# A change to a kernel

A Trainium2 kernel in raw Bass. Each change is traced through the code before it is run; then its result is given, and at the end why.

## The inputs

From the reference program:

~~~python
kernel_name = 'mk_seq_preln_d1_jaxref_r2_4bee9c'
~~~

The reference program's inputs, by name, type and shape:

~~~text
L0_attn_x: float32 [8, 1024, 512]
L0_attn_in_proj_w: float32 [2048, 512]
L0_attn_conv_w: float32 [1024, 1, 4]
L0_attn_conv_b: float32 [1024]
L0_attn_x_proj_w: float32 [33, 1024]
L0_attn_dt_w: float32 [1024, 1]
L0_attn_dt_b: float32 [1024]
L0_attn_A_log: float32 [16]
L0_attn_D_param: float32 [1024]
L0_attn_out_proj_w: float32 [512, 1024]
L0_ffn_rhs: float32 [512, 512]
~~~

## The kernel

This version passes the check below. Parts that the changes do not touch are left out, as marked.

~~~python
from contextlib import ExitStack
import numpy as np
import concourse.bass as bass
from concourse import mybir
F32 = mybir.dt.float32
BF16 = mybir.dt.bfloat16
I32 = mybir.dt.int32
ALU = mybir.AluOpType
ACT = mybir.ActivationFunctionType
AX = mybir.AxisListType
P = 128
BATCH, SEQ, D = 8, 1024, 512
DI = 1024
NS = 16
TAPS = 4
KD, KI = D // P, DI // P
HALF = 512
# ... lines 18 to 21 left out
NPROJ = 2 * NS + 1
NH = NS + 1
GATE_ROW = 16 * KI
# ... lines 25 to 31 stand in the diff
JOIN = 2.0 ** -5
_HALF_WIDTH = JOIN / (1.0 + 0.75 ** 0.5)
_A = 0.5 - 6.0 * _HALF_WIDTH ** 2 / 16.0
# ... lines 35 to 38 left out
NORM_DVE = ("stats", "mean_var", "var_eps", "square", "refine", "rstd", "xn")
NORM_ACT = ("log", "guess", "xnT")
NORM_PE = ("xnT",)
# ... lines 42 to 49 stand in the diff
END_ACT = ("yT0", "yT1", "log", "guess", "q_rounded", "q", "qT")
END_PE = ("hT", "yT0", "yT1", "flag", "attn", "qT", "ffn")
class Tile:
    def __init__(self, p, parity):
        self.p, self.parity = p, parity
        self.n = 2 * p + parity
    def shift(self, by):
        q = self.parity + by
        p = self.p + q // 2
# ... lines 59 to 74 stand in the diff
    return (tile, slot - by) if slot >= by else (tile.shift(-1), NS - by + slot)
def mamba_block(nc, x, w_in, conv_w, conv_b, w_x, dt_w, dt_b, a_log, d_skip, w_out, rhs_t, out):
    with ExitStack() as ctx:
        def sb(name, shape, dt=F32):
            return ctx.enter_context(nc.sbuf_tensor(name, shape, dt))
        def ps(name, shape, dt=F32):
            return ctx.enter_context(nc.psum_tensor(name, shape, dt))
        def sem(name):
            return ctx.enter_context(nc.semaphore(name))
        win = sb("win", [P, KD, 2 * DI])
# ... lines 85 to 88 left out
        dtw = sb("dtw", [P, DI])
        dtb = sb("dtb", [P, DI])
        dskip = sb("dskip", [P, DI])
        neg_a = sb("neg_a", [P, NS])
        pos_a = sb("pos_a", [P, NS])
        limit = sb("limit", [P, NS])
        ident = sb("ident", [P, P])
        ident_bf = sb("ident_bf", [P, P], BF16)
        tri_before = sb("tri_before", [P, P])
        tri_upto = sb("tri_upto", [P, P])
        ones = sb("ones", [P, P])
        not_last = sb("not_last", [P, 1])
        last_marks = sb("last_marks", [P, NS])
        keep = sb("keep", [P, PAIRS])
        rq = sb("rq", [P, KD, D], BF16)
# ... lines 104 to 111 stand in the diff
        nsmall = sb("nsmall", [P, 5])
        xn = sb("xn", [P, D])
        xnT = [sb(f"xnT{i}", [P, KD, P]) for i in range(2)]
        xi = sb("xi", [P, DI])
# ... lines 116 to 119 left out
        proj = sb("proj", [P, NPROJ])
        clast = sb("clast", [P, NS])
        gate = [sb(f"gate{i}", [P, DI]) for i in range(2)]
        crow = [sb(f"crow{i}", [P, NS]) for i in range(2)]
        brow = [sb(f"brow{i}", [P, NS]) for i in range(2)]
# ... lines 125 to 135 stand in the diff
        term = [sb(f"term{i}", [P, DI]) for i in range(2)]
        acc = [sb(f"acc{i}", [P, DI]) for i in range(2)]
        hrows = [sb(f"hrows{i}", [32 + NS, DI]) for i in range(2)]
        hend = [hrows[i][0:NS, :] for i in range(2)]
        hmain = [hrows[i][32:32 + NS, :] for i in range(2)]
        hfirst = sb("hfirst", [P, DI])
# ... lines 142 to 147 left out
        x2 = sb("x2", [P, D])
# ... lines 149 to 167 left out
        cum = [ps(f"cum{i}", [P, DI]) for i in range(2)]
        state = ps("state", [P, DI])
        fbank = ps("fbank", [P, HALF])
        ebank = ps("ebank", [P, HALF])
# ... lines 172 to 184 left out
        front_dve = sem("front_dve")
        front_act = sem("front_act")
        front_pe = sem("front_pe")
        front_pool = sem("front_pool")
        end_dve = sem("end_dve")
        end_act = sem("end_act")
        end_pe = sem("end_pe")
# ... lines 192 to 199 stand in the diff
        source_ready = sem("source_ready")
        state_ready = sem("state_ready")
        term_ready = sem("term_ready")
# ... lines 203 to 228 left out
        def stand(eng):
            eng.sem_inc(stood, 1)
# ... lines 231 to 346 left out
        def _(pool):
            nc.gpsimd.memset(flag[:, :], 0)
            nc.gpsimd.memset(ones[:, :], 1.0)
            nc.gpsimd.memset(ident[:, :], 0.0)
# ... lines 351 to 357 stand in the diff
            for h in hrows:
                nc.gpsimd.memset(h[:, :], 0.0)
            nc.gpsimd.memset(keep[:, :], 1.0).then_inc(consts_pool, 1)
# ... lines 361 to 364 left out
            nc.gpsimd.affine_select(out=tri_before[:, :], in_=ones[:, :], compare_op=ALU.is_gt, fill=0.0, base=0,
                                    pattern=[[1, P]], channel_multiplier=-1)
            nc.gpsimd.affine_select(out=tri_upto[:, :], in_=ones[:, :], compare_op=ALU.is_ge, fill=0.0, base=0,
# ... lines 368 to 374 left out
            def skip(t):
                earlier = t.shift(-2)
                pool.wait_ge(front_act, at(FRONT_ACT, t, "xc1"))
                if earlier is not None:
                    pool.wait_ge(end_dve, at(END_DVE, earlier, "gate"))
                pool.wait_ge(front_dve, at(FRONT_DVE, t, "poly"))
                stand(pool)
                nc.gpsimd.tensor_tensor(acc[t.parity][:, :], xc[:, :], dskip[:, :], ALU.mult).then_inc(front_pool, 1)
            def limit_step(t, s):
                if s == 0 and t.shift(-1) is None:
                    pool.wait_ge(limit_ready, 2)
                if s == 0:
                    pool.wait_ge(front_dve, at(FRONT_DVE, t, "delta"))
                user, old = before(t, s, 2)
                if user is not None:
                    pool.wait_ge(cum_ready, slot_at(user, old))
                if s == 2:
                    pool.wait_ge(abar_ready, t.n + 1)
# ... lines 393 to 407 stand in the diff
                    if isinstance(t.n, int) and t.n == TILES - 1:
                        pool.wait_ge(step_ready, slot_at(t, NS - 1))
                    else:
                        pool.wait_ge(front_dve, at(FRONT_DVE, t.shift(1), "delta"))
                        pool.wait_ge(step_ready, slot_at(t.shift(1), 3))
                    stand(pool)
                    nc.gpsimd.memset(hcarry, 0.0).then_inc(carry_cleared, 1)
                    pool.wait_ge(carry_cleared, t.n + 1)
                    pool.wait_ge(added, slot_at(t, NS - 1))
                    for s in range(1, NS):
# ... lines 418 to 420 left out
                        stand(pool)
# ... lines 422 to 426 left out
                    stand(pool)
                    nc.gpsimd.tensor_tensor(hmain[t.parity], hmain[t.parity], hcarry, ALU.add).then_inc(carry_merged, 1)
# ... lines 429 to 434 left out
                    pool.sem_inc(carry_merged, 1)
            def start():
                t = Tile(0, 0)
# ... lines 438 to 446 stand in the diff
                if s == 0:
                    if prev2 is not None:
                        pool.wait_ge(end_dve, at(END_DVE, prev2, "inv"))
                elif s == 1:
                    pool.wait_ge(carry_in, t.n + 1)
                elif s == 3 and prev2 is not None:
                    pool.wait_ge(end_dve, at(END_DVE, prev2, "out"))
                elif s == 4 and prev is not None:
                    pool.wait_ge(end_dve, at(END_DVE, prev, "fixg"))
                elif s == 8 and more2:
                    pool.wait_ge(norm_dve, at(NORM_DVE, t.shift(2), "var_eps"))
                elif s == 15 and prev is not None:
                    pool.wait_ge(end_dve, at(END_DVE, prev, "rstd"))
                elif s in AFTER_FRONT and more:
                    pool.wait_ge(front_dve, at(FRONT_DVE, nxt, AFTER_FRONT[s]))
                else:
                    pool.wait_ge(source_ready, slot_at(t, s))
            def body(t, more, more2):
# ... lines 465 to 478 stand in the diff
                        if s == 14:
                            skip(nxt)
            whole(pool, start, body, finish)
        @block.scalar
        def _(act):
# ... lines 484 to 486 left out
            nc.scalar.activation(ln_join, ln_join, ACT.Ln, bias=above)
            nc.scalar.activation(pos_a[:, :], neg_a[:, :], ACT.Exp).then_inc(consts_act, 1)
            for k in range(KD):
                act.wait_ge(consts_pe, k + 1)
                nc.scalar.activation(rq[:, k, :], fbank[:, 0:D // 2].bitcast(BF16), ACT.Copy).then_inc(consts_act, 1)
            act.wait_ge(consts_pe, KD + 1)
            nc.scalar.activation(rscale[:, :], ebank[:, :], ACT.Copy).then_inc(consts_act, 1)
            def guess_rstd(t, small, s, steps):
# ... lines 495 to 497 left out
                nc.scalar.activation(small[:, 2:3], small[:, 1:2], ACT.Exp, scale=-0.5).then_inc(s[1], 1)
            def norm_guess(t):
                guess_rstd(t, nsmall, (norm_dve, norm_act), (NORM_DVE, NORM_ACT))
            def norm_xnT(t):
                earlier = t.shift(-2)
                act.wait_ge(norm_pe, at(NORM_PE, t, "xnT"))
                if earlier is not None:
                    act.wait_ge(front_pe, at(FRONT_PE, earlier, "z1"))
                nc.scalar.activation(xnT[t.parity][:, :, :], eblocks4, ACT.Copy).then_inc(norm_act, 1)
            def evacuate(t, name, dst, src=None, func=ACT.Copy):
                act.wait_ge(front_pe, at(FRONT_PE, t, name))
                src = fbank[:, :] if src is None else src
                nc.scalar.activation(dst, src, func).then_inc(front_act, 1)
# ... lines 511 to 524 left out
            def front_tap3(t, h):
# ... lines 526 to 533 left out
                for k in range(4 * h, 4 * h + 4):
                    last = nc.scalar.activation(conv[:, k, :], xiT[:, k, tap:tap + P], ACT.Identity, bias=cb[:, k:k + 1],
                                                scale=cw[:, k, tap:tap + 1])
# ... lines 537 to 546 left out
            def front_xcT(t):
# ... lines 548 to 553 left out
                nc.scalar.activation(xcT[:, :, :], conv[:, :, :], ACT.Silu).then_inc(front_act, 1)
            def front_proj(t):
                prev = t.shift(-1)
                if prev is not None:
                    act.wait_ge(front_dve, at(FRONT_DVE, prev, "dt_lin"))
                evacuate(t, "proj", proj[:, :], fbank[:, 0:NPROJ])
            def front_abs(t):
                act.wait_ge(front_dve, at(FRONT_DVE, t, "dt_lin"))
                nc.scalar.activation(dt_y[:, :], dt_lin, ACT.Abs).then_inc(front_act, 1)
            def front_exp(t):
                act.wait_ge(front_act, at(FRONT_ACT, t, "abs"))
                nc.scalar.activation(dt_y[:, :], dt_y[:, :], ACT.Exp, scale=-1.0).then_inc(front_act, 1)
            def front_over(t):
                act.wait_ge(front_act, at(FRONT_ACT, t, "exp"))
                nc.scalar.activation(dt_over, dt_y[:, :], ACT.Relu, bias=below).then_inc(front_act, 1)
            def front_log(t):
                act.wait_ge(front_act, at(FRONT_ACT, t, "over"))
                nc.scalar.activation(dt_over, dt_over, ACT.Ln, bias=above).then_inc(front_act, 1)
            def front_square(t):
                earlier = t.shift(-2)
                act.wait_ge(front_dve, at(FRONT_DVE, t, "under"))
                if earlier is not None:
                    act.wait_ge(end_dve, at(END_DVE, earlier, "gate"))
                nc.scalar.activation(acc[t.parity][:, :], dt_y[:, :], ACT.Square, bias=square_bias, scale=SQUARE_SCALE)\
                    .then_inc(front_act, 1)
            def front_xc(t, h):
                act.wait_ge(front_dve, at(FRONT_DVE, t, "halo_out"))
                evacuate(t, f"xc{h}", xc[:, h * HALF:(h + 1) * HALF])
            def front_ct(t):
                earlier = t.shift(-2)
                if earlier is not None:
# ... lines 585 to 595 stand in the diff
                nc.scalar.activation(abar, step[0][:, :], ACT.Exp, scale=neg_a[:, 0:1]).then_inc(abar_ready, 1)
            def end_yT(t, h):
                act.wait_ge(end_pe, at(END_PE, t, f"yT{h}"))
                nc.scalar.activation(ygT[:, 4 * h:4 * h + 4, :], ebank[:, :].rearrange("p (k t) -> p k t", t=P),
                                     ACT.Copy).then_inc(end_act, 1)
            def end_guess(t):
                guess_rstd(t, esmall, (end_dve, end_act), (END_DVE, END_ACT))
            def end_q(t):
                act.wait_ge(end_dve, at(END_DVE, t, "inv"))
                nc.scalar.activation(xn2, xn2, ACT.Identity, bias=round_up, scale=esmall[:, 7:8]).then_inc(end_act, 1)
                act.wait_ge(end_act, at(END_ACT, t, "q_rounded"))
                nc.scalar.activation(q_bf[:, :], xn2, ACT.Identity, bias=round_back).then_inc(end_act, 1)
            def end_qT(t):
                act.wait_ge(end_pe, at(END_PE, t, "qT"))
                nc.scalar.activation(qT[:, :, :], ebank[:, 0:D // 2].bitcast(BF16).rearrange("p (k t) -> p k t", t=P),
                                     ACT.Copy).then_inc(end_act, 1)
            def decays(t, s):
                act.wait_ge(cum_ready, slot_at(t, s))
                user, old = before(t, s, 4)
# ... lines 615 to 635 stand in the diff
                        act.wait_ge(carry_sums, carry_at(t, s))
                        nc.scalar.activation(carried[:, :], state[:, :], ACT.Exp).then_inc(carry_decays, 1)
                with act.Else():
                    skip_carries(act, t, carry_decays)
            def start():
# ... lines 641 to 655 left out
                front_exp(t)
                front_over(t)
                front_xc(t, 1)
# ... lines 659 to 673 stand in the diff
                prev, nxt = t.shift(-1), t.shift(1)
                prev2 = prev.shift(-1) if prev is not None else None
                for s in range(NS):
                    ahead, slot = (t, s + 2) if s + 2 < NS else (nxt, s + 2 - NS)
                    if s == 0 and prev2 is not None:
                        end_q(prev2)
                    if more:
                        if s == 10:
                            front_exp(nxt)
                        if s == 11:
                            front_square(nxt)
# ... lines 685 to 693 stand in the diff
                        if s == 0:
                            front_xi(nxt, 0)
                        if s == 2:
# ... lines 697 to 704 left out
                            front_log(nxt)
                    if prev is not None:
                        if s in (4, 5):
# ... lines 708 to 715 stand in the diff
                        norm_guess(t.shift(2))
                    if more:
                        if s in (3, 4):
# ... lines 719 to 728 left out
                    if more:
                        if s == 9:
                            front_abs(nxt)
                        if s == 10:
# ... lines 733 to 741 stand in the diff
                        norm_xnT(t.shift(2))
            def end(t):
                end_q(t.shift(-1))
                finish(t)
                end_qT(t.shift(-1))
# ... lines 747 to 750 left out
                end_qT(t)
            whole(act, start, body, end)
        @block.tensor
        def _(pe):
            pe.wait_ge(consts_pool, 3)
            pe.wait_ge(consts_dve, 6)
            for k in range(KD):
# ... lines 758 to 760 left out
                for j in range(KD):
                    last = nc.tensor.transpose(turned[:, j * P:(j + 1) * P], rq_rows[:, j, k * P:(k + 1) * P], ident_bf[:, :])
                last.then_inc(consts_pe, 1)
            for j in range(KD):
                pe.wait_ge(consts_dve, 7 + j)
                last = nc.tensor.matmul(ebank[:, j * P:(j + 1) * P], ones[:, :], rdiags[j], start=True, stop=True)
            last.then_inc(consts_pe, 1)
            pe.wait_ge(consts_act, KD + 2)
            def front_free(t, name):
                k = FRONT_PE.index(name)
                if k > 0:
                    pe.wait_ge(front_act, at(FRONT_ACT, t, FRONT_PE[k - 1]))
                elif t.shift(-1) is not None:
                    pe.wait_ge(front_act, at(FRONT_ACT, t.shift(-1), "ct"))
            def turn4(src, bank=fbank):
                for j in range(4):
# ... lines 777 to 786 stand in the diff
                    pe.wait_ge(norm_act, at(NORM_ACT, t, "xnT"))
                    front_free(t, name)
                for k in (2 * part, 2 * part + 1):
                    last = nc.tensor.matmul(fbank[:, :], xnT[t.parity][:, k, :], win[:, k, col:col + HALF],
                                            start=(k == 0), stop=(k == KD - 1))
                if part == 1:
                    last.then_inc(front_pe, 1)
            def front_xiT(t, h):
                front_free(t, f"xiT{h}")
                turn4(lambda j: xi[:, (4 * h + j) * P:(4 * h + j + 1) * P]).then_inc(front_pe, 1)
            def front_proj(t):
                pe.wait_ge(front_act, at(FRONT_ACT, t, "xcT"))
                front_free(t, "proj")
                for k in range(KI):
                    last = nc.tensor.matmul(fbank[:, 0:NPROJ], xcT[:, k, :], wx[:, k, :], start=(k == 0), stop=(k == KI - 1))
                last.then_inc(front_pe, 1)
            def front_xc(t, h):
                front_free(t, f"xc{h}")
                turn4(lambda j: xcT[:, 4 * h + j, :]).then_inc(front_pe, 1)
            def front_ct(t):
                front_free(t, "ct")
# ... lines 808 to 822 stand in the diff
            def end_free(t, name):
                k = END_PE.index(name)
                tile = t if k > 0 else t.shift(-1)
# ... lines 826 to 828 left out
            def end_hT(t):
# ... lines 830 to 833 left out
                stand(pe)
                for k in range(KI):
                    last = nc.tensor.matmul(ends[:, k, :], hend[t.parity][:, k * P:(k + 1) * P], ct[t.parity][:, 1, P - NH:],
                                            start=True, stop=True)
                last.then_inc(end_pe, 1)
            def end_flag(t):
                end_free(t, "flag")
                nc.tensor.matmul(ebank[0:1, 0:1], hm[:, 0:1], ones[:, 0:1], start=True, stop=True).then_inc(end_pe, 1)
            def end_yT(t, h):
                pe.wait_ge(end_dve, at(END_DVE, t, "gate"))
                end_free(t, f"yT{h}")
                for j in range(4):
                    last = nc.tensor.transpose(ebank[:, j * P:(j + 1) * P], yg[:, (4 * h + j) * P:(4 * h + j + 1) * P], ident[:, :])
                last.then_inc(end_pe, 1)
            def end_attn(t, part):
                if part == 0:
                    pe.wait_ge(end_dve, at(END_DVE, t, "fixed"))
                    end_free(t, "attn")
                for k in (2 * part, 2 * part + 1):
# ... lines 853 to 863 stand in the diff
                for j in range(KD):
                    last = nc.tensor.transpose(turned[:, j * P:(j + 1) * P], q_bf[:, j * P:(j + 1) * P], ident_bf[:, :])
                last.then_inc(end_pe, 1)
            def end_ffn(t):
                end_free(t, "ffn")
                for k in range(KD):
                    last = nc.tensor.matmul(ebank[:, :], qT[:, k, :], rq[:, k, :], start=(k == 0), stop=(k == KD - 1))
                last.then_inc(end_pe, 1)
            def cumulate(t, s):
                pe.wait_ge(step_ready, slot_at(t, s))
                user, old = before(t, s, 2)
                if user is not None:
                    pe.wait_ge(source_ready, slot_at(user, old))
                for h in range(2):
                    cols = slice(h * HALF, (h + 1) * HALF)
# ... lines 879 to 891 stand in the diff
                with pe.If(other_carries(pe, t)):
                    pe.wait_ge(term_ready, slot_at(t, NS - 1))
                    stand(pe)
                    for s in range(1, NS):
                        pe.wait_ge(carry_logs, carry_at(t, s))
                        for cols in halves:
                            last = nc.tensor.matmul(state[:, cols], tri_upto[:, :], carried[:, cols], start=True, stop=True)
                        last.then_inc(carry_sums, 1)
                        pe.wait_ge(carry_decays, carry_at(t, s))
                        for cols in halves:
                            last = nc.tensor.matmul(state[:, cols], csel[:, :], hend[t.parity][:, cols], start=True, stop=True)
                        last.then_inc(carry_products, 1)
# ... lines 904 to 907 left out
            def start():
                t = Tile(0, 0)
                norm_xnT(t)
                for h in range(2):
                    front_in(t, f"xi{h}", h * HALF, 0)
                    front_in(t, f"xi{h}", h * HALF, 1)
                front_xiT(t, 0)
                front_xiT(t, 1)
                front_in(t, "z0", DI, 0)
                front_in(t, "z0", DI, 1)
                front_proj(t)
                front_xc(t, 0)
# ... lines 920 to 927 stand in the diff
                cumulate(t, 0)
                cumulate(t, 1)
            def body(t, more, more2):
                prev, nxt = t.shift(-1), t.shift(1)
                prev2 = prev.shift(-1) if prev is not None else None
                for s in range(NS):
                    if s + 2 < NS:
                        cumulate(t, s + 2)
                    elif more:
# ... lines 937 to 939 left out
                    if more:
                        if s == 0:
                            front_in(nxt, "xi0", 0, 1)
                        if s in (1, 2):
                            front_in(nxt, "xi1", HALF, s - 1)
                        if s in (3, 4):
# ... lines 946 to 952 stand in the diff
                        if s == 3:
                            end_hT(prev)
                        if s in (4, 5):
# ... lines 956 to 960 left out
                    if more:
                        if s in (5, 6):
                            front_in(nxt, "z0", DI, s - 5)
                        if s == 8:
                            front_proj(nxt)
                        if s in (9, 10):
# ... lines 967 to 975 stand in the diff
                        end_attn(prev, s - 8)
                    if more2 and s == 15:
                        front_in(t.shift(2), "xi0", 0, 0)
# ... lines 979 to 981 left out
            def end(t):
                finish(t)
                end_qT(t.shift(-1))
# ... lines 985 to 995 left out
        def _(dve):
# ... lines 997 to 1006 left out
            for k in range(KD):
                last = nc.vector.tensor_scalar(rhs_sb[:, k, :], rhs_sb[:, k, :], rinv[:, k:k + 1], ROUND, ALU.mult, ALU.add)
# ... lines 1009 to 1050 left out
            def front_tap(t, tap, h):
# ... lines 1052 to 1054 left out
                for k in range(4 * h, 4 * h + 4):
                    last = nc.vector.scalar_tensor_tensor(out=conv[:, k, :], in0=xiT[:, k, tap:tap + P],
# ... lines 1057 to 1062 left out
            def front_rows(t):
                prev, earlier = t.shift(-1), t.shift(-2)
                dve.wait_ge(front_act, at(FRONT_ACT, t, "proj"))
                if earlier is not None:
                    dve.wait_ge(term_ready, slot_at(earlier, NS - 1))
                if prev is not None:
                    dve.wait_ge(front_pe, at(FRONT_PE, prev, "ct"))
                nc.vector.tensor_copy(brow[t.parity][:, :], proj[:, 1:1 + NS]).then_inc(front_dve, 1)
                last_row = ident[:, P - 1:P]
                c = proj[:, 1 + NS:NPROJ]
                nc.vector.scalar_tensor_tensor(out=crow[t.parity][:, :], in0=c, scalar=not_last[:, :],
                                               in1=last_row.to_broadcast([P, NS]), op0=ALU.mult, op1=ALU.add).then_inc(front_dve, 1)
                nc.vector.scalar_tensor_tensor(out=clast[:, :], in0=c, scalar=last_row, in1=last_marks[:, :],
                                               op0=ALU.mult, op1=ALU.add).then_inc(front_dve, 1)
            def front_dt(t):
                dve.wait_ge(front_act, at(FRONT_ACT, t, "xcT"))
                nc.vector.scalar_tensor_tensor(out=dt_lin, in0=dtw[:, :], scalar=proj[:, 0:1], in1=dtb[:, :],
                                               op0=ALU.mult, op1=ALU.add).then_inc(front_dve, 1)
            def front_under(t):
                dve.wait_ge(front_act, at(FRONT_ACT, t, "over"))
                nc.vector.tensor_scalar(dt_y[:, :], dt_y[:, :], JOIN, None, ALU.min).then_inc(front_dve, 1)
            def front_log1p(t):
                dve.wait_ge(front_act, at(FRONT_ACT, t, "square"))
                done(nc.vector.scalar_tensor_tensor(out=dt_y[:, :], in0=acc[t.parity][:, :], scalar=SQUARE_ADD, in1=dt_y[:, :],
                                                    op0=ALU.add, op1=ALU.mult), front_dve, at(FRONT_DVE, t, "poly"))
                dve.wait_ge(front_act, at(FRONT_ACT, t, "ln"))
                nc.vector.scalar_tensor_tensor(out=dt_y[:, :], in0=dt_over, scalar=ln_join, in1=dt_y[:, :], op0=ALU.subtract,
                                               op1=ALU.add).then_inc(front_dve, 1)
            def front_delta(t):
                earlier = t.shift(-2)
# ... lines 1093 to 1099 stand in the diff
            def front_dx(t):
                earlier = t.shift(-2)
                dve.wait_ge(front_act, at(FRONT_ACT, t, "xc1"))
                dve.wait_ge(front_dve, at(FRONT_DVE, t, "delta"))
                if earlier is not None:
                    dve.wait_ge(source_ready, slot_at(earlier, NS - 1))
                nc.vector.tensor_tensor(dx[t.parity][:, :], delta[t.parity][:, :], xc[:, :], ALU.mult).then_inc(front_dve, 1)
            def carry_first(t):
# ... lines 1108 to 1110 left out
                nc.vector.scalar_tensor_tensor(out=abar, in0=abar, scalar=keep[:, bass.ds(t.p, 1)], in1=hfirst[:, :],
                                               op0=ALU.mult, op1=ALU.mult).then_inc(carry_in, 1)
            def end_gate(t):
                dve.wait_ge(added, slot_at(t, NS - 1))
                dve.wait_ge(carry_added, carry_at(t))
                dve.wait_ge(gate_ready, t.n + 1)
                nc.vector.tensor_tensor(yg, acc[t.parity][:, :], gate[t.parity][:, :], ALU.mult).then_inc(end_dve, 1)
            def end_h(t):
                dve.wait_ge(end_pe, at(END_PE, t, "hT"))
                dve.wait_ge(gate_row_loaded, GATE_ROW * (t.n + 1))
                nc.vector.tensor_reduce(hm[:, 0:1], ends[:, :, 1:NS], AX.XY, ALU.max, apply_absolute_value=True).then_inc(end_dve, 1)
                nc.vector.tensor_tensor(fix_gated[:, :], ends[:, :, NS], gate_last[:, :], ALU.mult).then_inc(end_dve, 1)
            def end_fixed(t):
                dve.wait_ge(end_act, at(END_ACT, t, "yT1"))
                dve.wait_ge(end_dve, at(END_DVE, t, "fixg"))
                nc.vector.tensor_tensor(ygT[:, :, P - 1], ygT[:, :, P - 1], fix_gated[:, :], ALU.add).then_inc(end_dve, 1)
# ... lines 1127 to 1135 left out
            def end_x2(t):
                dve.wait_ge(end_pe, at(END_PE, t, "attn"))
                dve.wait_ge(residual_loaded, 16 * (t.n + 1))
                nc.vector.tensor_tensor(x2[:, :], ebank[:, :], xres[:, :], ALU.add).then_inc(end_dve, 1)
            def end_moments(t):
                dve.wait_ge(end_dve, at(END_DVE, t, "x2"))
# ... lines 1142 to 1145 left out
            def end_scale(t):
# ... lines 1147 to 1151 left out
                done(nc.vector.tensor_reduce(esmall[:, 6:7], xn2, AX.X, ALU.max, apply_absolute_value=True),
                     end_dve, at(END_DVE, t, "amax"))
                done(nc.vector.tensor_scalar(esmall[:, 6:7], esmall[:, 6:7], 1e-12, 1.0 / INT8_MAX, ALU.max, ALU.mult),
                     end_dve, at(END_DVE, t, "scale"))
                nc.vector.reciprocal(esmall[:, 7:8], esmall[:, 6:7]).then_inc(end_dve, 1)
            def end_out(t):
                dve.wait_ge(end_pe, at(END_PE, t, "ffn"))
                done(nc.vector.scalar_tensor_tensor(out=res[:, :], in0=ebank[:, :], scalar=esmall[:, 6:7], in1=rscale[:, :],
                                                    op0=ALU.mult, op1=ALU.mult), end_dve, at(END_DVE, t, "scaled"))
                nc.vector.tensor_tensor(res[:, :], res[:, :], x2[:, :], ALU.add).then_inc(end_dve, 1)
            def source_of(t, s):
                if s == 0:
                    dve.wait_ge(front_dve, at(FRONT_DVE, t, "dx"))
                user, old = before(t, s, 2)
# ... lines 1166 to 1173 stand in the diff
                    dve.wait_ge(added, slot_at(user, old))
                    dve.wait_ge(last_saved[s % 2], ring_at(user, old))
                dve.wait_ge(decay_ready, slot_at(t, s))
                dve.wait_ge(state_ready, slot_at(t, s))
                if s == 0:
                    dve.wait_ge(carry_in, t.n + 1)
                    done(nc.vector.tensor_tensor(state[:, :], state[:, :], abar, ALU.add), state_full, t.n + 1)
                nc.vector.scalar_tensor_tensor(out=term[s % 2][:, :], in0=state[:, :], scalar=crow[t.parity][:, s:s + 1],
                                               in1=decay[s % 4][:, :], op0=ALU.mult, op1=ALU.mult).then_inc(term_ready, 1)
            def add(t, s):
                sums = acc[t.parity][:, :]
                if s == 0:
                    dve.wait_ge(front_pool, at(FRONT_POOL, t, "skip"))
                else:
                    dve.wait_ge(added, slot_at(t, s - 1))
                dve.wait_ge(term_ready, slot_at(t, s))
                nc.vector.tensor_tensor(sums, sums, term[s % 2][:, :], ALU.add).then_inc(added, 1)
            def finish(t):
                with dve.If(other_carries(dve, t)):
                    for s in range(1, NS):
# ... lines 1194 to 1200 left out
                        nc.vector.tensor_scalar(carried[:, :], delta[t.parity][:, :], neg_a[:, s:s + 1], LN_EPS,
                                                ALU.mult, ALU.max).then_inc(carry_logs, 1)
# ... lines 1203 to 1226 left out
            def body(t, more, more2):
                prev, nxt = t.shift(-1), t.shift(1)
                prev2 = prev.shift(-1) if prev is not None else None
# ... lines 1230 to 1334 left out
~~~

## The check

Each version is built for the chip and then run in the instruction-level simulator with its race detector on. The run must end, and the outputs must be finite and agree with the reference within bounds. A version can fail by a data race, a semaphore race, a deadlock, NaN or inf, wrong values, a read of memory that it has not written, or a refusal by the build. The simulator fills memory that was never written with NaN and refuses most reads of bytes that still belong to an earlier tile.

## Change 1, to the kernel above

~~~diff
--- before.py
+++ after.py
@@ -25,7 +25,7 @@
 FIRST_PARTS = 8
 EPS = 1e-10
 LN_EPS = float(np.log(np.float32(EPS)))
-LN_TOP = -LN_EPS
+TOP = 1.0 / EPS
 NORM_EPS = 1e-5
 INT8_MAX = 127.0
 ROUND = 12582912.0
@@ -42,8 +42,8 @@
 FRONT_DVE = ("halo_in", "tap0a", "tap1a", "tap2a", "tap0b", "tap1b", "tap2b", "halo_out", "b_rows", "c_rows", "c_last", "dt_lin", "under", "poly",
              "log1p", "delta", "dx")
 FRONT_ACT = ("xi0", "xi1", "xiT0", "tap3a", "xiT1", "tap3b", "z0", "xcT", "proj", "xc0", "abs", "exp", "over", "xc1",
-             "square", "ln", "z1", "total0", "total1", "ct")
-FRONT_PE = ("xi0", "xi1", "xiT0", "xiT1", "z0", "proj", "xc0", "xc1", "z1", "total0", "total1", "ct")
+             "square", "ln", "z1", "ct")
+FRONT_PE = ("xi0", "xi1", "xiT0", "xiT1", "z0", "proj", "xc0", "xc1", "z1", "ct")
 FRONT_POOL = ("skip",)
 END_DVE = ("gate", "habs", "fixg", "flag", "fixed", "x2", "stats", "mean_var", "var_eps", "square", "refine", "rstd",
            "xn2", "amax", "scale", "inv", "scaled", "out")
@@ -59,16 +59,12 @@
         return None if isinstance(p, int) and p < 0 else Tile(p, q % 2)
     def row(self):
         return self.parity * PARITY_ROWS + self.p * P
-ROOM_POOL = (0, 1, 2, 3, 4, 5, 6, 7, 8, 9, 10, 11, 12, 13, 14, 15)
 AFTER_FRONT = {5: "tap1a", 6: "tap0b", 7: "halo_out", 10: "dt_lin", 11: "under", 12: "log1p", 13: "delta", 14: "dx"}
 EXP_AND_LN = "natural_log_exp_and_others"
 def at(steps, tile, name):
     return tile.n * len(steps) + steps.index(name) + 1
 def slot_at(tile, slot):
     return tile.n * NS + slot + 1
-def room_at(tile, slot):
-    same = [s for s in range(NS) if (s in ROOM_POOL) == (slot in ROOM_POOL)]
-    return tile.n * len(same) + same.index(slot) + 1
 def ring_at(tile, slot):
     return 16 * (NS // 2 * tile.n + slot // 2 + 1)
 def before(tile, slot, by):
@@ -104,8 +100,8 @@
         rscale = sb("rscale", [P, D])
         rcol = sb("rcol", [P, KD])
         rinv = sb("rinv", [P, KD])
-        curve = sb("curve", [P, 7])
-        square_bias, below, above, ln_join, round_up, round_back, ln_top = (curve[:, i:i + 1] for i in range(7))
+        curve = sb("curve", [P, 6])
+        square_bias, below, above, ln_join, round_up, round_back = (curve[:, i:i + 1] for i in range(6))
         xt = sb("xt", [P, D])
         nstat = sb("nstat", [P, 6])
         nmv = sb("nmv", [P, 2])
@@ -125,11 +121,10 @@
         ct = [sb(f"ct{i}", [NS, 2, P]) for i in range(2)]
         delta = [sb(f"delta{i}", [P, DI]) for i in range(2)]
         dx = [sb(f"dx{i}", [P, DI]) for i in range(2)]
-        total = sb("total", [P, DI])
         ygT = sb("ygT", [P, KI, P])
         over = sb("over", [P, KI, P])
         step = [sb(f"step{i}", [P, DI]) for i in range(2)]
-        room = sb("room", [P, DI])
+        mixer = [sb(f"mixer{i}", [P, P]) for i in range(4)]
         sources = sb("sources", [P, 2, DI])
         source = [sources[:, i, :] for i in range(2)]
         decay = [sb(f"decay{i}", [P, DI]) for i in range(4)]
@@ -192,8 +187,7 @@
         residual_loaded = sem("residual_loaded")
         out_stored = sem("out_stored")
         step_ready = sem("step_ready")
-        room_ready = sem("room_ready")
-        limited = sem("limited")
+        mixer_ready = sem("mixer_ready")
         cum_ready = sem("cum_ready")
         growth_ready = sem("growth_ready")
         decay_ready = sem("decay_ready")
@@ -351,7 +345,7 @@
             nc.gpsimd.memset(hfirst[:, :], 0.0)
             nc.gpsimd.memset(last_marks[:, :], 0.0)
             for column, value in ((square_bias, SQUARE_BIAS), (below, -JOIN), (above, 1.0 + JOIN), (ln_join, 0.0),
-                                  (round_up, ROUND), (round_back, -ROUND), (ln_top, LN_TOP)):
+                                  (round_up, ROUND), (round_back, -ROUND)):
                 nc.gpsimd.memset(column, value)
             for h in halo:
                 nc.gpsimd.memset(h[:, :, :], 0.0)
@@ -393,15 +387,15 @@
                 stand(pool)
                 nc.gpsimd.tensor_scalar(step[s % 2][:, :], delta[t.parity][:, :], limit[:, s:s + 1], 0.0,
                                         ALU.min, ALU.max).then_inc(step_ready, 1)
-            def limit_sum(t, s):
-                if s == ROOM_POOL[0]:
-                    pool.wait_ge(front_act, at(FRONT_ACT, t, "total1"))
-                user, old = before(t, s, 1)
+            def mix(t, s):
+                if s == 0:
+                    pool.wait_ge(front_dve, at(FRONT_DVE, t, "b_rows"))
+                user, old = before(t, s, 4)
                 if user is not None:
-                    pool.wait_ge(growth_ready, slot_at(user, old))
+                    pool.wait_ge(state_ready, slot_at(user, old))
                 stand(pool)
-                nc.gpsimd.tensor_scalar(room[:, :], total[:, :], limit[:, s:s + 1], 0.0,
-                                        ALU.min, ALU.max).then_inc(limited, 1)
+                nc.gpsimd.tensor_scalar(mixer[s % 4][:, :], tri_upto[:, :], brow[t.parity][:, s:s + 1], 1.0,
+                                        ALU.mult, ALU.mult).then_inc(mixer_ready, 1)
             def finish(t):
                 with pool.If(other_carries(pool, t)):
                     a = acc[t.parity][:, :]
@@ -438,9 +432,8 @@
                 skip(t)
                 for s in range(3):
                     limit_step(t, s)
-                for s in range(2):
-                    if s in ROOM_POOL:
-                        limit_sum(t, s)
+                for s in range(3):
+                    mix(t, s)
             def turn(t, s, more, more2):
                 prev, nxt = t.shift(-1), t.shift(1)
                 prev2 = prev.shift(-1) if prev is not None else None
@@ -465,14 +458,12 @@
                 prev, nxt = t.shift(-1), t.shift(1)
                 for s in range(NS):
                     turn(t, s, more, more2)
-                    if s + 2 < NS and s + 2 in ROOM_POOL:
-                        limit_sum(t, s + 2)
-                    if more and s + 2 >= NS and s + 2 - NS in ROOM_POOL:
-                        limit_sum(nxt, s + 2 - NS)
                     if s + 3 < NS:
                         limit_step(t, s + 3)
+                        mix(t, s + 3)
                     elif more:
                         limit_step(nxt, s + 3 - NS)
+                        mix(nxt, s + 3 - NS)
                     if s == 0 and prev is not None:
                         finish(prev)
                     if more:
@@ -585,11 +576,6 @@
                     act.wait_ge(end_pe, at(END_PE, earlier, "hT"))
                     act.wait_ge(carry_logs, carry_at(earlier))
                 evacuate(t, "ct", ct[t.parity][:, :, :], fbank[0:NS, 0:2 * P].rearrange("s (a t) -> s a t", a=2))
-            def front_total(t, h):
-                prev = t.shift(-1)
-                if prev is not None:
-                    act.wait_ge(growth_ready, slot_at(prev, NS - 1))
-                evacuate(t, f"total{h}", total[:, h * HALF:(h + 1) * HALF], (fbank, ebank)[h][:, :])
             def decay_once(t):
                 act.wait_ge(step_ready, slot_at(t, 0))
                 act.wait_ge(front_pe, at(FRONT_PE, t, "xc1"))
@@ -615,21 +601,9 @@
                 if user is not None:
                     act.wait_ge(term_ready, slot_at(user, old))
                 nc.scalar.activation(decay[s % 4][:, :], cum[s % 2][:, :], ACT.Exp, scale=neg_a[:, s:s + 1]).then_inc(decay_ready, 1)
-            def rooms(t, s):
-                if s == min(x for x in range(NS) if x not in ROOM_POOL):
-                    act.wait_ge(front_act, at(FRONT_ACT, t, "total1"))
-                user, old = before(t, s, 1)
-                if user is not None:
-                    act.wait_ge(growth_ready, slot_at(user, old))
-                nc.scalar.activation(room[:, :], total[:, :], ACT.Relu, bias=ln_top, scale=neg_a[:, s:s + 1]).then_inc(room_ready, 1)
             def growths(t, s):
                 act.wait_ge(decay_ready, slot_at(t, s))
-                if s in ROOM_POOL:
-                    act.wait_ge(limited, room_at(t, s))
-                    nc.scalar.activation(cum[s % 2][:, :], room[:, :], ACT.Exp, scale=pos_a[:, s:s + 1]).then_inc(growth_ready, 1)
-                else:
-                    act.wait_ge(room_ready, room_at(t, s))
-                    nc.scalar.activation(cum[s % 2][:, :], room[:, :], ACT.Exp, bias=ln_top, scale=-1.0).then_inc(growth_ready, 1)
+                nc.scalar.activation(cum[s % 2][:, :], cum[s % 2][:, :], ACT.Exp, scale=pos_a[:, s:s + 1]).then_inc(growth_ready, 1)
             def finish(t):
                 with act.If(other_carries(act, t)):
                     for s in range(1, NS):
@@ -659,15 +633,11 @@
                 front_square(t)
                 front_log(t)
                 front_gate(t, 1)
-                front_total(t, 0)
-                front_total(t, 1)
                 front_ct(t)
                 norm_guess(t.shift(1))
                 norm_xnT(t.shift(1))
                 decay_once(t)
                 for s in range(2):
-                    if s not in ROOM_POOL:
-                        rooms(t, s)
                     decays(t, s)
                     growths(t, s)
             def body(t, more, more2):
@@ -685,9 +655,8 @@
                         if s == 15:
                             decay_once(nxt)
                     if more or s + 2 < NS:
-                        if slot not in ROOM_POOL:
-                            rooms(ahead, slot)
                         decays(ahead, slot)
+                        growths(ahead, slot)
                     if s == 0 and prev is not None:
                         finish(prev)
                     if more:
@@ -708,8 +677,6 @@
                             end_yT(prev, s - 4)
                         if s == 14:
                             end_guess(prev)
-                    if more or s + 2 < NS:
-                        growths(ahead, slot)
                     if prev2 is not None and s == 0:
                         end_qT(prev2)
                     if more2 and s == 8:
@@ -733,9 +700,6 @@
                             front_xc(nxt, 1)
                         if s == 12:
                             front_gate(nxt, 1)
-                        if s == 13:
-                            front_total(nxt, 0)
-                            front_total(nxt, 1)
                         if s == 14:
                             front_ct(nxt)
                     if more2 and s == 14:
@@ -777,10 +741,10 @@
                     last = nc.tensor.transpose(bank[:, j * P:(j + 1) * P], src(j), ident[:, :])
                 return last
             def norm_xnT(t):
-                prev = t.shift(-1)
+                ended = t.shift(-3)
                 pe.wait_ge(norm_dve, at(NORM_DVE, t, "xn"))
-                if prev is not None:
-                    pe.wait_ge(front_act, at(FRONT_ACT, prev, "total1"))
+                if ended is not None:
+                    pe.wait_ge(end_dve, at(END_DVE, ended, "x2"))
                 turn4(lambda j: xn[:, j * P:(j + 1) * P], ebank).then_inc(norm_pe, 1)
             def front_in(t, name, col, part):
                 if part == 0:
@@ -808,15 +772,6 @@
                 pe.wait_ge(front_dve, at(FRONT_DVE, t, "c_last"))
                 nc.tensor.transpose(fbank[0:NS, 0:P], crow[t.parity][:, :], ident[:, :])
                 nc.tensor.transpose(fbank[0:NS, P:2 * P], clast[:, :], ident[:, :]).then_inc(front_pe, 1)
-            def front_total(t, h):
-                earlier = t.shift(-2)
-                pe.wait_ge(front_dve, at(FRONT_DVE, t, "delta"))
-                if h == 0:
-                    front_free(t, "total0")
-                elif earlier is not None:
-                    pe.wait_ge(end_dve, at(END_DVE, earlier, "x2"))
-                nc.tensor.matmul((fbank, ebank)[h][:, :], tri_before[:, :], delta[t.parity][:, h * HALF:(h + 1) * HALF],
-                                 start=True, stop=True).then_inc(front_pe, 1)
             emptied = {"hT": (end_dve, END_DVE, "fixg"), "flag": (end_dve, END_DVE, "flag"), "yT0": (end_act, END_ACT, "yT0"),
                        "yT1": (end_act, END_ACT, "yT1"), "attn": (end_dve, END_DVE, "x2"),
                        "qT": (end_act, END_ACT, "qT"), "ffn": (end_dve, END_DVE, "scaled")}
@@ -853,11 +808,9 @@
                     last = nc.tensor.matmul(ebank[:, :], ygT[:, k, :], wout[:, k, :], start=(k == 0), stop=(k == KI - 1))
                 if part == 3:
                     last.then_inc(end_pe, 1)
-            def end_qT(t, turned_in=None, summed_in=None):
+            def end_qT(t, turned_in=None):
                 if turned_in is not None:
                     pe.wait_ge(norm_act, at(NORM_ACT, turned_in, "xnT"))
-                if summed_in is not None:
-                    pe.wait_ge(front_act, at(FRONT_ACT, summed_in, "total1"))
                 pe.wait_ge(end_act, at(END_ACT, t, "q"))
                 end_free(t, "qT")
                 turned = ebank[:, 0:D // 2].bitcast(BF16)
@@ -879,13 +832,14 @@
                     last = nc.tensor.matmul(cum[s % 2][:, cols], tri_before[:, :], step[s % 2][:, cols], start=True, stop=True)
                 last.then_inc(cum_ready, 1)
             def states(t, s):
+                pe.wait_ge(mixer_ready, slot_at(t, s))
                 pe.wait_ge(source_ready, slot_at(t, s))
                 user, old = before(t, s, 1)
                 if user is not None:
                     pe.wait_ge(term_ready, slot_at(user, old))
                 for h in range(2):
                     cols = slice(h * HALF, (h + 1) * HALF)
-                    last = nc.tensor.matmul(state[:, cols], tri_upto[:, :], source[s % 2][:, cols], start=True, stop=True)
+                    last = nc.tensor.matmul(state[:, cols], mixer[s % 4][:, :], source[s % 2][:, cols], start=True, stop=True)
                 last.then_inc(state_ready, 1)
             def finish(t):
                 halves = (slice(0, HALF), slice(HALF, DI))
@@ -920,8 +874,6 @@
                 front_xc(t, 1)
                 front_in(t, "z1", DI + HALF, 0)
                 front_in(t, "z1", DI + HALF, 1)
-                front_total(t, 0)
-                front_total(t, 1)
                 front_ct(t)
                 norm_xnT(t.shift(1))
                 front_in(t.shift(1), "xi0", 0, 0)
@@ -946,7 +898,7 @@
                             front_xiT(nxt, s - 3)
                     if prev2 is not None:
                         if s == 0:
-                            end_qT(prev2, nxt if more else None, t)
+                            end_qT(prev2, nxt if more else None)
                         if s == 1:
                             end_ffn(prev2)
                     if prev is not None:
@@ -967,9 +919,6 @@
                             front_xc(nxt, s - 9)
                         if s in (11, 12):
                             front_in(nxt, "z1", DI + HALF, s - 11)
-                        if s == 13:
-                            front_total(nxt, 0)
-                            front_total(nxt, 1)
                         if s == 14:
                             front_ct(nxt)
                     if prev is not None and s in (9, 10, 11):
@@ -1093,7 +1042,6 @@
                 dve.wait_ge(front_dve, at(FRONT_DVE, t, "log1p"))
                 if earlier is not None:
                     dve.wait_ge(step_ready, slot_at(earlier, NS - 1))
-                    dve.wait_ge(front_pe, at(FRONT_PE, earlier, "total1"))
                     dve.wait_ge(carry_logs, carry_at(earlier))
                 nc.vector.scalar_tensor_tensor(out=delta[t.parity][:, :], in0=dt_lin, scalar=0.0, in1=dt_y[:, :], op0=ALU.max,
                                                op1=ALU.add).then_inc(front_dve, 1)
@@ -1166,8 +1114,8 @@
                 if user is not None:
                     dve.wait_ge(state_ready, slot_at(user, old))
                 dve.wait_ge(growth_ready, slot_at(t, s))
-                nc.vector.scalar_tensor_tensor(out=source[s % 2], in0=cum[s % 2][:, :], scalar=brow[t.parity][:, s:s + 1],
-                                               in1=dx[t.parity][:, :], op0=ALU.mult, op1=ALU.mult).then_inc(source_ready, 1)
+                nc.vector.scalar_tensor_tensor(out=source[s % 2], in0=cum[s % 2][:, :], scalar=TOP,
+                                               in1=dx[t.parity][:, :], op0=ALU.min, op1=ALU.mult).then_inc(source_ready, 1)
             def term_of(t, s):
                 user, old = before(t, s, 2)
                 if user is not None:
~~~

### Trace

1. Hunks in order.
 - Constants: `LN_TOP` goes and `TOP = 1.0 / EPS` comes in.
 - `FRONT_ACT`/`FRONT_PE` lose `total0`, `total1`, leaving 18 and 10 names.
 - `ROOM_POOL` and `room_at` go.
 - `curve` shrinks to 6 columns, and the memset list loses `ln_top`.
 - Buffers: `total` and `room` (4 KiB each per partition) go; four `mixer` tiles of 512 B come in.
 - Semaphores: `room_ready` and `limited` go; `mixer_ready` comes in.
 - Pool: `limit_sum` becomes `mix`, placed after `limit_step`.
 - ACT: `front_total` and `rooms` go; `growths` works in place on `cum` and moves next to `decays`.
 - PE: `front_total` goes; `norm_xnT` and `end_qT` change their waits; `states` uses `mixer` and waits for `mixer_ready`.
 - DVE: `front_delta` loses the `total1` wait; `source_of` uses `TOP`, min, mult.

2. Names and counts. `at` derives both index and multiplier from the tuples, so 18 and 10 names stay consistent where increments match. The removed `total` increments were one per half on each of PE and ACT, equal to the names removed. Six columns are unpacked by `range(6)`, and the memset list has six entries. Left-out lines might still name `LN_TOP` or `total`; nothing printed does. SBUF shrinks by 6 KiB and a little more.

3. Is the new algebra equal to the old? Formerly growth was exp(pos_a · clamp(total, 0, limit)), with `total` the exclusive sum of delta through `tri_before`. Now `cum` is the exclusive sum of `step = max(min(delta, limit), 0)`, growth is exp(pos_a · cum), and the DVE takes min with 1e10. For non-negative delta, min(sum of min(delta, limit), limit) equals min(sum of delta, limit), so after the DVE min the value agrees, provided `limit` is 23.03/pos_a; its lines are left out. B moves from a factor on the source row to `mixer[k, m] = tri_upto[k, m] * brow[k]`. The matmul contracts over partition k, the row of `source`, so the product is the same.

4. `mix` traced. For s = 0 it waits for `b_rows` of t, written by `tensor_copy(brow...)`. Slots 0 to 3 of tile 0 take mixers 0 to 3 with no user. Slot 4 waits `state_ready` for slot 0, value 1, whose matmul read mixer 0. Slot 0 of tile 1 waits slot 12 of tile 0, value 13. `states` waits `mixer_ready >= 16n + s + 1`, and the Pool increments in slot order, so the counts agree. Could `brow` be overwritten while the Pool reads it? `front_rows(t)` waits `term_ready` of the tile two back, slot 15; that term followed `state_ready`, which followed `mixer_ready`. That chain orders it. Operands are SBUF only, with a [P,1] scalar, legal for GpSimd, which may not touch PSUM.

5. Can `mix` close a waiting cycle? At Pool turn s, `mix(t, s+3)` waits for state s-1. That state needs `mixer_ready` s, produced at turn s-4, source s-1, and term s-2. Source s-1 needs growth s-1, which now needs only decay s-1, hence cum s-1 and step s-1, all issued at earlier turns. `limit_step(s+3)` waits cum s+1, whose step came at turn s-2. At s = 13 `mix(nxt, 0)` waits `b_rows` of nxt; that turn has already waited for `delta` of nxt, later in the DVE list. No edge points forward among printed lines.

6. `growths` in place: reads and writes `cum[s % 2]`. `act.wait_ge(decay_ready, ...)` orders it after the decay read. `source_of` waits `growth_ready`; `cumulate` of s+2 waits `source_ready` of s. Each `cum` half pair owns two banks, and PE, ACT and DVE take turns. PSUM to PSUM fp32 is allowed for ScalarE, which may read and write 4-byte data there. The move ahead of `finish(prev)` adds no wait on another engine.

7. `ebank` after the lost `total1` waits. In body t the PE runs `norm_xnT(t+2)`, which waits x2 of t-1; attn of t-1, up to s 11, is the last earlier user. The next body's `end_qT(prev2, nxt)` has prev2 = t-1 and nxt = t+2, so it waits for that very xnT evacuation. At the start, `norm_xnT(1)` has no ended tile; does it overrun the xnT(0) read? `front_in(0, "xi0", ..., 0)` earlier on the PE waits `norm_act` for xnT(0). For tile 2, `front_in(t.shift(1), "xi0", 0, 0)` in `start` has waited for xnT(1). Ordered in each case.

8. `delta`: the removed `total1` wait guarded only the removed matmul. `step_ready` and `carry_logs` remain for the other readers.

9. Range of the new exponential. Formerly its argument was at most pos_a · limit, about 23, so at most 1e10. Now the argument is pos_a · cum with up to 127 earlier rows summed, and nothing clamps before the Exp: `activation(cum, cum, ACT.Exp, scale=pos_a[:, s:s + 1])`. Only each step is bounded, at a log of 23. fp32 overflows past 88.7, so four saturated rows, or 127 rows averaging 0.70 in pos_a · delta, suffice. `delta` is a softplus, near 0.69 for an input near zero. Sixteen state columns, if they spread to rates well above 1, would pass 88.7 easily; the drawn inputs are not printed, so this is likely rather than proven. The old clamp would matter only when the argument exceeds 23, which its presence suggests does occur.

10. What follows from an overflow? `cum` holds +inf, and the DVE's `op0=ALU.min` with 1e10 returns 1e10 before the multiply, so the output itself would be finite and right. Yet inf has then been written to PSUM by an instruction, and non-finite values on the way count as a failure. The clamp sits one instruction too late to prevent that write. The `decays` side, exp(-large), goes to zero and is harmless.

11. Weighing. Synchronisation, slots and algebra close on printed lines. What remains is the unclamped Exp, whose overflow depends on data but on no schedule; it would be met in the first tile, at late rows of some state column. If infinities in intermediates were tolerated, the version should agree with the reference. The forecast is a stop on inf written by `growths`.

Verdict before the run: it produces NaN or inf (chance of passing: 36 in 100).

### Result

The version produced NaN or inf.

~~~text
NonfiniteError: dt.float32@cum0_set:[[1024, 128], [1, 1024]]_acted has 95832 nonfinite elements, 73.114013671875%
~~~

## Trying a fix

Steps 9 and 10 found it: the unclamped Exp in `growths` left 95832 nonfinite elements, 73.1% of `cum0`'s 128 by 1024. The exponent must be bounded beforehand. ScalarE can do so in place with Relu, adding no dependency on another engine; DVE's min is too late.

~~~diff
--- before.py
+++ after.py
@@ -27,4 +27,5 @@
 LN_EPS = float(np.log(np.float32(EPS)))
 TOP = 1.0 / EPS
+LN_TOP = -LN_EPS
 NORM_EPS = 1e-5
 INT8_MAX = 127.0
@@ -101,6 +102,6 @@
         rcol = sb("rcol", [P, KD])
         rinv = sb("rinv", [P, KD])
-        curve = sb("curve", [P, 6])
-        square_bias, below, above, ln_join, round_up, round_back = (curve[:, i:i + 1] for i in range(6))
+        curve = sb("curve", [P, 7])
+        square_bias, below, above, ln_join, round_up, round_back, ln_top = (curve[:, i:i + 1] for i in range(7))
         xt = sb("xt", [P, D])
         nstat = sb("nstat", [P, 6])
@@ -189,4 +190,5 @@
         step_ready = sem("step_ready")
         mixer_ready = sem("mixer_ready")
+        room_ready = sem("room_ready")
         cum_ready = sem("cum_ready")
         growth_ready = sem("growth_ready")
@@ -346,5 +348,5 @@
             nc.gpsimd.memset(last_marks[:, :], 0.0)
             for column, value in ((square_bias, SQUARE_BIAS), (below, -JOIN), (above, 1.0 + JOIN), (ln_join, 0.0),
-                                  (round_up, ROUND), (round_back, -ROUND)):
+                                  (round_up, ROUND), (round_back, -ROUND), (ln_top, LN_TOP)):
                 nc.gpsimd.memset(column, value)
             for h in halo:
@@ -604,5 +606,8 @@
             def growths(t, s):
                 act.wait_ge(decay_ready, slot_at(t, s))
-                nc.scalar.activation(cum[s % 2][:, :], cum[s % 2][:, :], ACT.Exp, scale=pos_a[:, s:s + 1]).then_inc(growth_ready, 1)
+                nc.scalar.activation(cum[s % 2][:, :], cum[s % 2][:, :], ACT.Relu, bias=ln_top,
+                                     scale=neg_a[:, s:s + 1]).then_inc(room_ready, 1)
+                act.wait_ge(room_ready, slot_at(t, s))
+                nc.scalar.activation(cum[s % 2][:, :], cum[s % 2][:, :], ACT.Exp, bias=ln_top, scale=-1.0).then_inc(growth_ready, 1)
             def finish(t):
                 with act.If(other_carries(act, t)):
~~~

Relu leaves max(0, LN_TOP - a·cum), so the Exp argument never exceeds LN_TOP, about 23.03, and the result stays near 1e10. `decay_ready` orders the decay read before the overwrite; `room_ready` rises once per slot, matching `slot_at`. The added semaphore replaces a removed one, and `curve` regains four bytes per partition. Subtracting near 23 costs a few rounding units. The main risk is a schedule fault that the early stop hid, for instance around `ebank` or left-out DVE lines. Chance of passing: 77 in 100.

The patched version passed the check.

The run confirms that the Relu bound removes the nonfinite values and that no other fault shows in the check; the patched version was not run on a chip. The patch cures the overflow. The result of the Exp is at most about 1e10, not always near it. The patch gives up part of the simplification: `LN_TOP`, a `curve` column and a semaphore return, and `growths` takes a second ScalarE pass per slot. That pass is new: before change 1 `ROOM_POOL` held all 16 slots, so `rooms` was never called and the Pool's `limit_sum` set the bound. Its "a·cum" guesses at left-out lines: `neg_a` is likely the negative of `pos_a`. The DVE's min stays.

## Why change 1 failed

The rule that decides the case comes from the message: a nonfinite result of an activation on the way is refused, even if a later instruction would remove it. Before the change, `limit_sum` clamped `total` to `limit` into `room`, and the Exp read only `room`, so its argument was already bounded.

On a chip, if the Exp gives infinity, min(inf, 1e10) would give 1e10 and a finite source, so by the code only the checker likely objects; not run.

The trace in hindsight. Steps 9 and 10 decided it, and their numbers hold: four rows at 23.03 give 92.1, over 88.7, and 88.7/127 is about 0.70. Step 9 left the data open ("likely rather than proven"); the stop shows that the drawn inputs do overflow, and in most of the tensor. Step 10's assumption that intermediates count is settled by the message for this activation's result. Step 11's place, the first tile at late rows, is not: the message gives neither tile nor row, and its 95832 elements need at least 94 of the 128 rows, so the overflow is not confined to a few late rows. Still unseen are the formula for `limit` (steps 3 and 9), the call place of `norm_xnT` in the PE body, and the slot of attn part 0 (step 7; parts 1 to 3 at slots 9 to 11 are printed). The first stop left the synchronisation findings of steps 4 to 8 open; the patched version, which keeps those waits, passed with the race detector on.

To carry over. When a clamp moves from before an exponential to after it, and the check refuses nonfinite values on the way, see that the exponential's own argument cannot overflow over the full accumulated sum; a per-row clamp upstream does not hold a 127-row sum to the limit of one row, and a later min does not stop infinity from being written.
